# A change to a kernel

A Trainium2 kernel in raw Bass. Each change is traced through the code before it is run; then its result is given, and at the end why.

## The inputs

From the reference program:

~~~python
kernel_name = 'mk_decoder_postln_d1_seqx_r8_0944d7'
~~~

The reference program's inputs, by name, type and shape:

~~~text
x: float32 [4, 256, 256]
ctx_1024: float32 [4, 256, 128]
L0_attn_wq: float32 [256, 256]
L0_attn_bq: float32 [256]
L0_attn_wk: float32 [256, 256]
L0_attn_bk: float32 [256]
L0_attn_wv: float32 [256, 256]
L0_attn_bv: float32 [256]
L0_attn_wg: float32 [256, 256]
L0_attn_bg: float32 [256]
L0_attn_wo: float32 [256, 256]
L0_attn_bo: float32 [256]
L0_attn_gn_w: float32 [256]
L0_attn_gn_b: float32 [256]
L0_attn_gamma: float32 [16]
L0_xattn_in_proj_w: float32 [256, 128]
L0_xattn_conv_w: float32 [256, 4]
L0_xattn_conv_b: float32 [256]
L0_xattn_x_proj_w: float32 [40, 256]
L0_xattn_dt_proj_w: float32 [256, 8]
L0_xattn_dt_proj_b: float32 [256]
L0_xattn_A_log: float32 [256, 16]
L0_xattn_D: float32 [256]
L0_ffn_Wg: float32 [8, 256]
L0_ffn_W1: float32 [896, 256]
L0_ffn_W2: float32 [256, 896]
L0_ffn_W3: float32 [896, 256]
L0_ffn_A1: float32 [8, 32, 256]
L0_ffn_B1: float32 [8, 896, 32]
L0_ffn_A2: float32 [8, 32, 896]
L0_ffn_B2: float32 [8, 256, 32]
L0_ffn_A3: float32 [8, 32, 256]
L0_ffn_B3: float32 [8, 896, 32]
~~~

## The kernel

This version passes the check below. Parts that the changes do not touch are left out, as marked.

~~~python
import concourse.bass as bass
from concourse import mybir
from contextlib import ExitStack
B, S, H = 4, 256, 256
P = 128
NT, NH2 = S // P, H // P
HEADS, DH = 16, 16
GH = P // DH
DI, DS, DR, DC = 256, 16, 8, 4
E, R, F = 8, 32, 896
FM = F // P
EPS = 1e-5
# ... lines 13 to 35 left out
PER_W = 2 * F // BLOCK
# ... lines 37 to 43 stand in the diff
    q_ready=2, qm_ready=2, qd_ready=1, k_ready=2, gate_lin=2, gate_tanh=1, gate_ready=1, v_ready=4, kd_ready=1,
    kv_ready=1, sc_ready=8, av_done=4, gn_step=12, gn_pow=1, ro_lin=2, ro_ready=1, xb_ready=1,
# ... lines 46 to 50 left out
    a2_ready=3, down_done=1, r3_ready=8, r3_pow=1, y_ready=2,
)
GIVEN = ("xs_used", "xsum_ready", "r3_ready", "a2_ready", "xs_ready", "s_ready", "q3_ready", "y_out")
# ... lines 54 to 65 stand in the diff
XF_BANK = [1, 0, 2, 0, 2, 0] + [(m + 1) % 2 for m, _ in MAIN]
XF_BANK_LAST = [1, 0, 2, 0, 2, 2] + [(1, 0, 3, 4)[m % 4] for m, _ in MAIN]
FILLED_LAST = (0, 1, 4, 5)
# ... lines 69 to 88 left out
def decoder_layer(nc, x, xT, ctxT, vec, rows, gamma, wattn, wssm, wdt, wroute, wff, wsp, out):
# ... lines 90 to 94 left out
    with ExitStack() as ctx:
        def sb(name, *shape, dtype=f32):
            return ctx.enter_context(nc.sbuf_tensor(name, list(shape), dtype))
# ... lines 98 to 103 stand in the diff
        bv_row, bo_row = (rows_sb[:, i, :] for i in range(2))
        wattn_sb = sb("wattn_sb", P, 5, 2, H)
        wq, wk, wv, wg, wo = (wattn_sb[:, i] for i in range(5))
# ... lines 107 to 115 left out
        A1, A3, B2 = (ffw(n, 2) for n in ("A1", "A3", "B2"))
        A2, W2 = ffw("A2", FM), ffw("W2", FM)
        def v_(name):
            a, b_ = VEC[name]
            return vec_sb[:, a:b_]
# ... lines 121 to 123 left out
        headavg = sb("headavg", P, P)
        bgh = sb("bgh", P, 2)
# ... lines 126 to 153 left out
        xT_sb = sb("xT_sb", P, 2, S)
        xn_sb = sb("xn_sb", P, NT, H)
        q_sb = sb("q_sb", P, 2, S)
        qm = sb("qm", P, 2, 2, S)
        parity = sb("parity", P, 2)
        qd = sb("qd", P, 2, P)
        kT = sb("kT", P, 2, S)
        fth = sb("fth", P, 2, S)
        glin = fth
        gth = sb("gth", P, 2, S)
        gate = gth
        vpad = sb("vpad", P, NT, 2, H)
        kv = sb("kv", P, 2, P)
        sc = sb("sc", P, 2, 4, P)
        kd = sc[:, 0, 0:2].rearrange("p a i -> p (a i)")
        gst = sb("gst", P, 2, 6)
        gmv = sb("gmv", P, 2, 2)
        geps = sb("geps", P, 2, 2)
        gdev = sb("gdev", P, 2)
        gavg = sb("gavg", P, 2, 2)
        gsq = sb("gsq", P, 2)
        gvar = sb("gvar", P, 2)
# ... lines 176 to 211 left out
        xsum = sb("xsum", P, 2, S)
# ... lines 213 to 229 left out
        r3 = keep
        st3 = sb("st3", P, NT, 6)
        ve3 = sb("ve3", P, NT)
        mv3 = sb("mv3", P, NT, 2)
        rs3 = sb("rs3", P, NT)
        yo = keep
        gen = [ps(f"gen{i}", P, 512) for i in range(2)]
        xf = [ps(f"xf{i}", P, 2, S) for i in range(2)]
# ... lines 238 to 243 stand in the diff
        dub = [brow[:, 0], brow[:, 1], crow[:, 0], crow[:, 1]]
        first_c = am[:].bitcast(f32).rearrange("p a k n t -> p (a k n) t")
        wflat = wsplit[:].rearrange("p q w t f -> p q w (t f)")
# ... lines 247 to 265 stand in the diff
            return ap.rearrange("p (t n) -> p t n", n=n)
        def batches(eng, first, stage):
# ... lines 268 to 272 left out
        def _(sp):
# ... lines 274 to 296 left out
            def feed_forward_weights(piece):
                for name in FF_PIECES[piece]:
                    if name in SPLIT:
# ... lines 300 to 302 left out
                        if i == 3:
                            sp.wait_ge(sem["c_first0"], 16)
                            sp.wait_ge(sem["duT_filled"], 1)
                            sp.wait_ge(sem["bT_filled"], 1)
# ... lines 307 to 311 left out
                            sp.dma_start(raw[i % 2], wsp[i]).then_inc(sem[f"w_raw{i % 2}"], 16)
# ... lines 313 to 323 stand in the diff
                    need(sp, "out_ready", b, max(2 * c - 2, 0))
# ... lines 325 to 336 stand in the diff
            masks()
# ... lines 338 to 343 stand in the diff
            spread(B - 1)
            store(B - 1)
            need(sp, "y_out", B, 0)
        @block.gpsimd
        def _(pool):
# ... lines 349 to 369 left out
            for i in range(6):
                view = spread_raw[:, min(i, 4) * P:(min(i, 4) + 1) * P].rearrange("q (e r) -> q e r", r=R)
                step, base = (-1, -(E * (i // 2) + 4 * (i % 2))) if i < 4 else (0, -(2 * E + i - 4))
# ... lines 373 to 433 left out
            def stage(b, fb, nb):
# ... lines 435 to 449 left out
                for n, (m, k) in enumerate(MAIN):
# ... lines 451 to 462 left out
                    if k == 1:
# ... lines 464 to 467 left out
                        need(pool, "xsum_ready", fb, MAIN[n - 4][0] + 1 if n >= 4 else 0)
# ... lines 469 to 474 stand in the diff
# ... lines 475 to 482 left out
        def _(act):
            act.wait_ge(sem["w_vec"], 16)
            act.activation(nega[:], v_("alog").rearrange("p (j n) -> p j n", j=2), ACT.Exp).then_inc(sem["act_const"], 1)
            act.wait_ge(sem["dve_const"], 3)
            act.wait_ge(sem["pool_const"], 1)
            def decays(b, i):
# ... lines 489 to 492 left out
# ... lines 493 to 499 stand in the diff
                    act.activation(to[:, :, 0:1], mhalf[:].unsqueeze(2), ACT.Copy, scale=0.0)
                for n in range(UN):
                    s_ = c * UN + n
# ... lines 503 to 509 stand in the diff
                g = bank(b, "IN")
                need(act, "drive_ready", b, 0)
                act.activation(xpad[:, :, DC - 1:], g, ACT.Copy).then_inc(sem["conv_in"], 1)
                for j in range(2):
                    act.activation(cv[:, j], g[:, j], ACT.Identity, bias=cbh[:, j:j + 1],
                                   scale=cwh[:, j, DC - 1:DC]).then_inc(sem["conv_in"], 1)
            def conv_tanh(b):
                need(act, "conv_step", b, 6)
                act.activation(cth, cv[:], ACT.Tanh).then_inc(sem["conv_tanh"], 1)
# ... lines 519 to 526 left out
                    act.activation(kT[:, t], g[:, t], ACT.Identity, bias=v_("bk")[:, t:t + 1]).then_inc(sem["k_ready"], 1)
# ... lines 528 to 531 left out
            def positive(b, g):
                for j in range(2):
                    act.activation(dt_pos[:, j], g[:, j], ACT.Relu, bias=v_("dtb")[:, j:j + 1]).then_inc(sem["dt_parts"], 1)
# ... lines 535 to 537 left out
            def softplus_exp(b):
                g = bank(b, "DT")
                for j in range(2):
                    act.activation(dt_abs[:, j], g[:, j], ACT.Abs, bias=v_("dtb")[:, j:j + 1]).then_inc(sem["dt_parts"], 1)
                if b == 0:
                    positive(b, g)
# ... lines 544 to 562 stand in the diff
            def z_columns(b):
                g = bank(b, "Z")
                act.activation(zT[:], g, ACT.Copy, scale=0.5).then_inc(sem["zT_ready"], 1)
            def normed(b, src, dst, ready, done):
                need(act, ready, b, 1)
                for t in range(NT):
                    act.activation(dst[:, t], src[:, t], ACT.Identity, bias=nm[:, t:t + 1], scale=rs[:, t:t + 1]
                                   ).then_inc(sem[done], 1)
            def am_high(fb, which):
                for i in which:
# ... lines 573 to 579 stand in the diff
# ... lines 580 to 591 left out
            def rates(b):
                act.wait_ge(sem["bT_filled"], 1)
                act.activation(bT[:], bT_ps[:, 0, 0:NT * DS].rearrange("p (t n) -> p t n", t=NT), ACT.Copy
                               ).then_inc(sem["bT_ready"], 1)
            def drive_columns(b, c):
                if c == 0:
                    act.wait_ge(sem["bT_ready"], 1)
                    act.wait_ge(sem["duT_filled"], 1)
                need(act, "drive_ready", b, max(2 * c - 2, 0))
                for n in range(c * UN, (c + 1) * UN):
# ... lines 602 to 607 stand in the diff
                    act.activation(rlin[:, t], ret[:, t], ACT.Identity, bias=gshift[:, t:t + 1],
                                   scale=gscale[:, t:t + 1]).then_inc(sem["ro_lin"], 1)
            def z_input(b, r1):
                normed(b, r1, x1, "r1_shift", "x1_ready")
                need(act, "x1_ready", b, 2)
                act.activation(zth[:], x1[:], ACT.Tanh, scale=0.5).then_inc(sem["z_tanh"], 1)
            def first(b, nb):
# ... lines 615 to 641 left out
                for i in range(UNITS):
# ... lines 643 to 646 left out
                    if i == 3:
# ... lines 648 to 653 stand in the diff
# ... lines 654 to 658 left out
            def seam(b, nb):
# ... lines 660 to 665 left out
# ... lines 666 to 671 stand in the diff
                    low_rank(nb)
            def later(b, fb):
# ... lines 674 to 683 left out
                for i in range(2):
# ... lines 685 to 698 stand in the diff
                    need(act, "dt_step", b, 3)
                    start_y(b)
                am_high(fb, (2, 3))
                if b is not None:
                    decays(b, 1)
            def stage(b, fb, nb):
                later(b, fb)
                for n in range(len(MAIN)):
                    need(act, "xf_filled", fb, X_MAIN + n + 1)
# ... lines 708 to 714 stand in the diff
# ... lines 715 to 740 left out
        def _(pe):
            def mm(o, l, r, **kw):
                return pe.matmul(o, l, r, skip_group_check=True, **kw)
            def gen_free(b, i):
                readers = [READ[name] for name in order(b)] + GEN_END
                earlier = [k for k in range(i) if gen_at(b, k) == gen_at(b, i)]
# ... lines 747 to 755 stand in the diff
                    need(pe, "state_ready", b, 0)
# ... lines 757 to 770 left out
            def project(b, name, w):
                g = gen_bank(b, name, S)
                for t in range(2):
# ... lines 774 to 779 stand in the diff
                for j in range(2):
                    last = mm(g[:, j], w_in[:, j * P:(j + 1) * P], ctx_sb[:], start=True, stop=True)
                last.then_inc(sem["gen_filled"], 1)
# ... lines 783 to 787 left out
                last.then_inc(sem["gen_filled"], 1)
# ... lines 789 to 794 left out
                last.then_inc(sem["bT_filled"], 1)
# ... lines 796 to 800 left out
                last.then_inc(sem["duT_filled"], 1)
# ... lines 802 to 804 left out
                    pe.wait_ge(sem["bT_ready"], 1)
# ... lines 806 to 808 left out
                        pe.wait_ge(sem["dub_ready"], NT * (c * UN + s + 1))
# ... lines 810 to 813 left out
            def step_size(b):
# ... lines 815 to 818 left out
                last.then_inc(sem["gen_filled"], 1)
            def token_values(b):
                g = gen_bank(b, "V", H)
                for t in range(NT):
                    for k in range(2):
                        last = mm(g[:, t], xT_sb[:, k, t * P:(t + 1) * P], wv[:, k], start=(k == 0), stop=(k == 1))
# ... lines 825 to 838 stand in the diff
                                  start=(p_ == 0), stop=(p_ == 1))
                last.then_inc(sem["gen_filled"], 1)
            def flip_add(cols, src, first, last):
                for t in range(NT):
                    done = mm(acc[:, t, cols], src[:, t * P:(t + 1) * P], ident[:], is_transpose=True,
# ... lines 844 to 858 left out
            def base(fb, n):
                m, k = MAIN[n]
                xf_free(fb, X_MAIN + n)
                if n == 0:
                    pe.wait_ge(sem["dve_high"], 2 * PER_W)
                    pe.wait_ge(sem["w_low"], 2 * PER_W)
                    need(pe, "xl_ready", fb, 1)
                for half in range(2):
                    for t in range(2):
                        for i, (wp, xp) in enumerate(PARTS):
                            mm(xf[xf_bank(fb, X_MAIN + n)][:, half], wsplit[:, wp, half, t, m * P:(m + 1) * P], x2s[:, xp, t],
                               start=(half == 0 and t == 0 and i == 0), stop=False)
            def hidden(fb, n, based):
                m, k = MAIN[n]
                if k == 1:
                    xf_free(fb, X_MAIN + n)
                o = xf[xf_bank(fb, X_MAIN + n)]
                fs_ = slice(m * P, (m + 1) * P)
                if k == 0 and not based:
                    base(fb, n)
                for half in range(2):
                    if n == 0:
                        pe.wait_ge(sem["act_high"], 2 * PER_W)
                        pe.wait_ge(sem["w_low"], BLOCKS - PER_W + 1)
                        pe.wait_ge(sem["dve_low"], PER_W - 1)
                        need(pe, "aml_ready", fb, half + 1)
                    if n == 2:
                        need(pe, "aml_pool", fb, half + 1)
                    for t in range(2):
                        for wp, xp in PARTS:
                            last = mm(o[:, half], wsplit[:, wp, 2 + half, t, fs_], am[:, xp, 2 * half + k, t], start=False,
                                      stop=(t == 1 and wp == 1))
                last.then_inc(sem["xf_filled"], 1)
# ... lines 892 to 907 left out
            def spread_rows(fb, i):
                xf_free(fb, i)
                for t in range(1 if i == X_RW else 2):
                    last = mm(xf[xf_bank(fb, i)][:, t], spreadw[:, 2 * (i - X_MK) + t], rtT[:], start=True, stop=True)
                last.then_inc(sem["xf_filled"], 1)
# ... lines 913 to 928 stand in the diff
            def values(b, r):
                t = r // 2
                need(pe, "sc_ready", b, 2 * r + 2)
                if r == 0:
# ... lines 933 to 939 stand in the diff
                        for k in range(2):
                            w = 2 * (r % 2) + k
                            last = mm(ret[32 * w:32 * w + 32, t, cs],
                                      vpad[:, chunk, p_, t * P + 32 * w:t * P + 32 * w + 32], sc[:, k, 2 * chunk + p_],
                                      start=(t == 0 and chunk == 0 and p_ == 0), stop=(p_ == 1 and chunk == 0))
                if r % 2 == 1:
# ... lines 946 to 948 left out
# ... lines 949 to 974 stand in the diff
                last.then_inc(sem["gen_filled"], 1)
            def expert_inputs(half, w):
                for t in range(2):
                    for k in range(2):
                        last = mm(a2p[half][:, t], w[:, k, t * P:(t + 1) * P], x2T[:, k], start=(k == 0), stop=(k == 1))
                last.then_inc(sem["a_filled"], 1)
            def first(b, nb):
# ... lines 982 to 999 left out
                for i in range(UNITS):
# ... lines 1001 to 1013 left out
                    if i == 6:
# ... lines 1015 to 1026 stand in the diff
                xf_free(fb, X_X2)
# ... lines 1028 to 1048 left out
            def seam(b, fb, nb):
# ... lines 1050 to 1066 left out
                else:
                    pe.wait_ge(sem["dub_ready"], NT * DS)
# ... lines 1069 to 1073 left out
                        end_sum(fb)
# ... lines 1075 to 1104 stand in the diff
                    if n == len(MAIN) - 1:
                        shrink(fb, n - LAG)
                    if b is not None and 1 <= n <= 4:
# ... lines 1108 to 1114 stand in the diff
                            if MAIN[n - LAG][0] == 0:
# ... lines 1116 to 1143 left out
        def _(dve):
# ... lines 1145 to 1157 left out
            dve.tensor_scalar(bgh[:], v_("bg"), 0.5, None, ALU.mult).then_inc(dc, 1)
            dve.tensor_scalar(cwh[:].rearrange("p j k -> p (j k)"), v_("cw"), 0.5, None, ALU.mult).then_inc(dc, 1)
            dve.tensor_scalar(cbh[:], v_("cb"), 0.5, None, ALU.mult).then_inc(dc, 1)
            dve.wait_ge(sem["act_const"], 1)
            dve.tensor_scalar(nega[:], nega[:], -1.0, None, ALU.mult).then_inc(dc, 1)
            dve.wait_ge(dc, 4)
# ... lines 1164 to 1169 stand in the diff
                need(dve, "conv_in", b, 3)
                for k in range(DC - 1):
                    for j in range(2):
# ... lines 1173 to 1175 left out
                        dve.scalar_tensor_tensor(cv[:, j], xpad[:, j, k:k + S], cwh[:, j, k:k + 1], cv[:, j],
# ... lines 1177 to 1183 stand in the diff
                    for p_ in range(2):
                        dve.tensor_tensor(pairs(vpad[:, t, p_])[:, :, p_], pairs(g[:, t])[:, :, p_],
                                          pairs(bv_row)[:, :, p_], ALU.add).then_inc(sem["v_ready"], 1)
            def token_keys(b):
                g = bank(b, "KN", H)
                heads = lambda ap: ap.rearrange("p (h d) -> p h d", d=DH)
                dve.tensor_tensor(heads(kd), heads(g[:, 0]), dmask[:, :, P - 1:P].broadcast_to([P, HEADS, DH]), ALU.mult
                                  ).then_inc(sem["kd_ready"], 1)
# ... lines 1192 to 1199 left out
            def step_sum(b):
                need(dve, "dt_step", b, 2)
                need(dve, "dt_log", b, 1)
                dve.tensor_tensor(dt_w[:], dt_w[:], dt_ln[:], ALU.add).then_inc(sem["dt_step"], 1)
                need(dve, "dt_step", b, 3)
                need(dve, "dt_parts", b, 4)
                dve.tensor_tensor(delta[:], dt_w[:], dt_pos[:], ALU.add).then_inc(sem["dt_step"], 1)
            def chunk_state(b):
                g = bank(b, "KV", P)
                dve.tensor_tensor(kv[:], g[:, 0:2], headblk[:].unsqueeze(1).broadcast_to([P, 2, P]), ALU.mult
# ... lines 1210 to 1216 stand in the diff
                need(dve, "drive_ready", b, i + 1)
                drive, rate = flat(ring[:, i % RING]), flat(decay_of(b, i))
                dve.tensor_tensor_scan(rate if i in BANKED else drive, rate, drive, 0.0,
                                       ALU.mult, ALU.add).then_inc(sem["state_ready"], 1)
            def times_c(b, i):
# ... lines 1222 to 1225 left out
                unit = ring[:, i % RING]
# ... lines 1227 to 1236 stand in the diff
                for i in which:
# ... lines 1238 to 1254 left out
            def norm_apply(b, src, mv_, rs_, dst, pow_, done):
                need(dve, pow_, b, 1)
                for t in range(NT):
                    dve.tensor_scalar(dst[:, t], src[:, t], mv_[:, t, 0:1], rs_[:, t:t + 1], ALU.subtract, ALU.mult
                                      ).then_inc(sem[done], 1)
# ... lines 1260 to 1267 left out
            def first(b, nb):
# ... lines 1269 to 1282 left out
                for i in range(UNITS):
# ... lines 1284 to 1297 left out
                        group_scale(b)
# ... lines 1299 to 1308 stand in the diff
                crossed(b)
# ... lines 1310 to 1325 left out
            def later(b, fb):
# ... lines 1327 to 1330 left out
                if fb > 0:
# ... lines 1332 to 1344 stand in the diff
# ... lines 1345 to 1350 left out
                if b is not None:
# ... lines 1352 to 1357 stand in the diff
                    dve.bn_stats(gst[:, t], ret[:, t]).then_inc(sem["gn_step"], 1)
                need(dve, "gn_step", b, 2)
                dve.memset(geps[:, :, 1], EPS).then_inc(sem["gn_step"], 1)
# ... lines 1361 to 1376 stand in the diff
                need(dve, "gn_step", b, 10)
                dve.tensor_tensor(gms[:], gscale[:], gavg[:, :, 0], ALU.mult).then_inc(sem["gn_step"], 1)
                need(dve, "gn_step", b, 11)
                dve.tensor_tensor(gshift[:], v_("gnb"), gms[:], ALU.subtract).then_inc(sem["gn_step"], 1)
            def attended(b, r1):
                g = bank(b, G_OUT, H)
                need(dve, "xb_ready", b, 1)
                dve.tensor_tensor(r1[:], g, xb[:], ALU.add).then_inc(sem["r1_ready"], 1)
# ... lines 1385 to 1545 left out
~~~

## The check

Each version is built for the chip and then run in the instruction-level simulator with its race detector on. The run must end, and the outputs must be finite and agree with the reference within bounds. A version can fail by a data race, a semaphore race, a deadlock, NaN or inf, wrong values, a read of memory that it has not written, or a refusal by the build. The simulator fills memory that was never written with NaN and refuses most reads of bytes that still belong to an earlier tile.

## Change 1, to the kernel above

~~~diff
--- before.py
+++ after.py
@@ -37,7 +37,6 @@
 FF_PIECES = [("W1",), ("W3",), ("B3",), ("A1", "A3"), ("A2",), ("W2",), ("B2",)]
 PER = dict(
     x_in=16, xn_in=16, ctx_in=16, bc_out=16, b_in0=64, b_in1=64, c_in0=64, c_in1=64, y_out=16,
-    gen_filled=21,
     conv_in=3, conv_step=6, conv_tanh=1, u_ready=1, dbl_ready=1, dt_parts=4, dt_exp=1, dt_log=1, dt_step=4,
     du_ready=1, decay_ready=2 * DS, drive_ready=UNITS, state_ready=UNITS, out_ready=UNITS,
     y_init=2, y_part=UNITS + 1, zT_ready=1,
@@ -54,12 +53,17 @@
 READ = dict(IN=("conv_in", 3), Q=("q_ready", 2), K=("k_ready", 2), V=("v_ready", 4), DBL=("dbl_ready", 1),
             KN=("kd_ready", 1), DT=("dt_parts", 4), GATE=("gate_lin", 2), KV=("kv_ready", 1))
 FIRST = ("IN", "Q", "DBL", "DT", "K", "V", "KN", "GATE", "KV")
-LATER = ("IN", "Q", "DBL", "DT", "K", "V", "KN", "GATE", "KV")
+SECOND = ("IN", "Q", "DBL", "DT", "K", "V", "KN", "KV")
+LATER = ("IN", "Q", "DBL", "DT", "KN", "KV")
 GEN_END = [("sc_ready", i + 1) for i in range(8)] + [("gn_step", 6), ("gn_step", 9), ("r1_ready", 1), ("zT_ready", 1)]
-G_SC = len(LATER)
-(G_MEAN, G_VAR, G_OUT, G_Z) = range(G_SC + 8, G_SC + 12)
+G_MEAN, G_VAR, G_OUT, G_Z = range(8, 12)
 def order(b):
-    return FIRST if b == 0 else LATER
+    return (FIRST, SECOND, LATER, LATER)[b]
+def g_sc(b):
+    return len(order(b))
+GEN_BASE = [sum(len(order(k)) + len(GEN_END) for k in range(b)) for b in range(B + 1)]
+SPARES = [("K", 3), ("G", 3), ("V", 3), ("K", 2), ("G", 2), ("V", 2)]
+SPARE_STEP = {6: 0, 8: 1, 9: 2, 10: 3, 11: 4, 12: 5}
 MAIN = [(0, 0), (1, 0), (0, 1), (1, 1), (2, 0), (3, 0), (2, 1), (3, 1), (4, 0), (5, 0), (4, 1), (5, 1), (6, 0), (6, 1)]
 XF = [("xl_ready", 1), ("lg_ready", 1), ("rtT_ready", 1), ("mk_ready", 1), ("mk_ready", 2), ("rw_ready", 1)] + [("q3_ready", n + 1) for n in range(len(MAIN))]
 X_X2, X_LG, X_RT, X_MK, X_MD, X_RW, X_MAIN = range(7)
@@ -98,6 +102,9 @@
         def ps(name, *shape):
             return ctx.enter_context(nc.psum_tensor(name, list(shape), f32))
         pow_dram = nc.dram_tensor("pow_dram", (HEADS, SKEW, 2 * P), f32, kind="Internal").ap()
+        k_dram = nc.dram_tensor("k_dram", (2, P, 2, S), f32, kind="Internal").ap()
+        g_dram = nc.dram_tensor("g_dram", (2, P, 2, S), f32, kind="Internal").ap()
+        v_dram = nc.dram_tensor("v_dram", (2, P, NT, 2, H), f32, kind="Internal").ap()
         bc_dram = nc.dram_tensor("bc_dram", (B, 2 * DS, S), f32, kind="Internal").ap()
         vec_sb = sb("vec_sb", P, NVEC)
         rows_sb = sb("rows_sb", P, 2, H)
@@ -238,6 +245,9 @@
         a2p = [ps(f"a2p{i}", P, 2, S) for i in range(2)]
         ret = ps("ret", P, 2, S)
         acc = ps("acc", P, 2, S)
+        spare_x = {b: sc[:, i].rearrange("p h i -> p (h i)").rearrange("p (k t) -> p k t", k=2) for i, b in enumerate((3, 2))}
+        spare_ps = [gen[1][:].rearrange("p (t n) -> p t n", n=S), ret]
+        spare_k, spare_g = qm[:, 0], qm[:, 1]
         xf += [acc] + [g[:].rearrange("p (t n) -> p t n", n=S) for g in gen]
         duT, bT_ps = a2p[0], a2p[1]
         drives = [xf[0], xf[1], a2p[1]]
@@ -247,19 +257,33 @@
         sem = {n: ctx.enter_context(nc.semaphore(n)) for n in PER}
         for n in ("w_vec", "w_rows", "w_gamma", "w_attn", "w_ssm", "w_dt", "w_route", "w_ff", "pow_out", "mask_in",
                   "pool_const", "dve_const", "act_const", "pow_step", "spread_const", "w_raw0", "w_raw1", "w_rawb", "act_high", "dve_high", "w_low", "dve_low", "c_first0", "c_first1",
-                  "bT_filled", "bT_ready", "duT_filled", "dub_ready"):
+                  "bT_filled", "bT_ready", "duT_filled", "dub_ready",
+                  "gen_filled", "g1_filled", "x_spare2", "x_spare3", "spare_filled", "spare_k_ready", "spare_g_ready",
+                  "spare_v_ready", "k_out", "g_out", "v_out", "k_back", "g_back", "v_back"):
             sem[n] = ctx.enter_context(nc.semaphore(n))
         block = ctx.enter_context(nc.Block())
         def raw_block(w, c):
             return b3_raw[c][:, 0:BLOCK] if w == 3 else raw[w % 2][:, c * BLOCK:(c + 1) * BLOCK]
         def gen_at(b, i):
-            return i % 2 if b == 0 or i < G_SC + 8 else 0
+            return i % 2 if i < g_sc(b) + 8 else 0
+        def glin_of(b):
+            return fth if b < 2 else xsum
         def decay_of(b, i):
             return v3(gen[1][:], S) if b > 0 and i in BANKED else decay[:, SLOT.get(i, i % 2) if b > 0 else i % 2]
         def need(eng, name, b, n):
-            value = b * PER[name] + n
+            value = (GEN_BASE[b] if name == "gen_filled" else b * PER[name]) + n
             if value > 0:
                 eng.wait_ge(sem[name], value + (name in GIVEN))
+        def keys_in(eng, b):
+            if b < 2:
+                need(eng, "k_ready", b, 2)
+            else:
+                eng.wait_ge(sem["k_back"], 16 * (b - 1))
+        def values_in(eng, b):
+            if b < 2:
+                need(eng, "v_ready", b, 4)
+            else:
+                eng.wait_ge(sem["v_back"], 16 * (b - 1))
         def of(ap, b):
             return ap[b]
         def v3(ap, n):
@@ -313,11 +337,41 @@
                     else:
                         a, z = FFW[name]
                         sp.dma_start(wff_sb[:, a:z], wff[:, a:z]).then_inc(sem["w_ff"], 16)
+            def spare_inputs():
+                need(sp, "av_done", 0, 4)
+                for b in (3, 2):
+                    sp.dma_start(spare_x[b], of(xT, b)).then_inc(sem[f"x_spare{b}"], 16)
+            def spill():
+                for i, (kind, b) in enumerate(SPARES):
+                    turn = i // 3 + 1
+                    if kind == "K":
+                        sp.wait_ge(sem["spare_k_ready"], 2 * turn)
+                        sp.dma_start(k_dram[b - 2], spare_k).then_inc(sem["k_out"], 16)
+                    elif kind == "G":
+                        sp.wait_ge(sem["spare_g_ready"], 2 * turn)
+                        sp.dma_start(g_dram[b - 2], spare_g).then_inc(sem["g_out"], 16)
+                    else:
+                        sp.wait_ge(sem["spare_v_ready"], 4 * turn)
+                        sp.dma_start(v_dram[b - 2], vpad[:]).then_inc(sem["v_out"], 16)
+            def values_back(b):
+                need(sp, "av_done", b - 1, 4)
+                sp.wait_ge(sem["v_out"], 32)
+                sp.dma_start(vpad[:], v_dram[b - 2]).then_inc(sem["v_back"], 16)
+            def keys_back(b):
+                need(sp, "gen_filled", b - 1, g_sc(b - 1) + G_Z + 1)
+                sp.wait_ge(sem["k_out"], 32)
+                sp.dma_start(kT[:], k_dram[b - 2]).then_inc(sem["k_back"], 16)
+            def gates_back(b):
+                need(sp, "a_filled", b - 1, 2)
+                sp.wait_ge(sem["g_out"], 32)
+                sp.dma_start(xsum[:], g_dram[b - 2]).then_inc(sem["g_back"], 16)
             def spread(b):
                 need(sp, "dbl_ready", b, 1)
                 sp.dma_start(of(bc_dram, b), dbl[DR:, :]).then_inc(sem["bc_out"], 16)
                 need(sp, "bc_out", b, 16)
                 for c in range(DS // UN):
+                    if c == 2 and b >= 2:
+                        gates_back(b)
                     need(sp, "drive_ready", b, max(2 * c - 2, 0))
                     sp.dma_start(brow[:, c % 2], of(bc_dram, b)[c * UN:(c + 1) * UN].partition_broadcast(P)
                                  ).then_inc(sem[f"b_in{c % 2}"], 16)
@@ -325,12 +379,15 @@
                     sp.dma_start(crow[:, c % 2], of(bc_dram, b)[DS + c * UN:DS + (c + 1) * UN].partition_broadcast(P)
                                  ).then_inc(sem[f"c_in{c % 2}"], 16)
             def reload(b):
-                need(sp, "gen_filled", b - 1, LATER.index("IN") + 1)
+                need(sp, "gen_filled", b - 1, order(b - 1).index("IN") + 1)
                 sp.dma_start(ctx_sb[:], of(ctxT, b)).then_inc(sem["ctx_in"], 16)
-                need(sp, "gen_filled", b - 1, LATER.index("GATE") + 1)
+                need(sp, "gen_filled", b - 1, order(b - 1).index(("GATE", "V", "Q")[b - 1]) + 1)
                 sp.dma_start(xT_sb[:], of(xT, b)).then_inc(sem["x_in"], 16)
                 need(sp, "r1_ready", b - 1, 1)
                 sp.dma_start(xn_sb[:], of(x, b)).then_inc(sem["xn_in"], 16)
+                if b >= 2:
+                    values_back(b)
+                    keys_back(b)
             def store(fb):
                 need(sp, "y_ready", fb, 2)
                 sp.dma_start(of(out, fb), yo[:]).then_inc(sem["y_out"], 16)
@@ -338,6 +395,8 @@
             for piece in range(len(FF_PIECES)):
                 feed_forward_weights(piece)
             reload(1)
+            spare_inputs()
+            spill()
             for b in range(1, B - 1):
                 spread(b)
                 reload(b + 1)
@@ -469,6 +528,8 @@
                         pool.tensor_tensor(xs[:, n % 4], fq[:, m % 2], ratioT[:], ALU.mult).then_inc(sem["xs_ready"], 1)
                         early = MAIN.index((m, 0))
                         need(pool, "xs_ready", fb, m + 1)
+                        if b is not None and m == 0:
+                            need(pool, "gate_ready", b, 1)
                         if b is not None and m == 2:
                             need(pool, "av_done", b, 4)
                         pool.tensor_tensor(xsums[m], xs[:, early % 4], xs[:, n % 4], ALU.add
@@ -493,7 +554,7 @@
                 if b == 0 or i not in BANKED:
                     need(act, "state_ready", b, {9: 4, 12: 5, 14: 10}.get(i, max(i - 1, 0)) if b > 0 else max(i - 1, 0))
                 elif i == BANKED[0]:
-                    need(act, "sc_ready", b, 7)
+                    need(act, "sc_ready", b, 8)
                 else:
                     need(act, "out_ready", b, max(k for k in BANKED if k < i) + 1)
                 if b > 0 and i in BANKED:
@@ -503,7 +564,7 @@
                     act.activation(to[:, n, 1:], delta[:, j, 1:], ACT.Exp, scale=nega[:, j, s_:s_ + 1]
                                    ).then_inc(sem["decay_ready"], 1)
             def bank(b, name):
-                i = G_Z if name == "Z" else order(b).index(name)
+                i = g_sc(b) + G_Z if name == "Z" else order(b).index(name)
                 need(act, "gen_filled", b, i + 1)
                 return v3(gen[gen_at(b, i)][:], S)
             def conv_input(b):
@@ -544,19 +605,23 @@
                 need(act, "dt_parts", b, 2)
                 act.activation(dt_e, dt_abs[:], ACT.Exp, scale=-1.0).then_inc(sem["dt_exp"], 1)
             def softplus_log(b):
-                g = bank(b, "DT")
                 need(act, "dt_exp", b, 1)
                 act.activation(dt_ln[:], dt_e, ACT.Ln, bias=1.0).then_inc(sem["dt_log"], 1)
-                if b > 0:
-                    positive(b, g)
             def gate_linear(b):
-                g = bank(b, "GATE")
+                if b == 0:
+                    g = bank(b, "GATE")
+                else:
+                    g = ret
+                    act.wait_ge(sem["g1_filled"], 1)
                 for t in range(2):
                     act.activation(glin[:, t], g[:, t], ACT.Identity, bias=bgh[:, t:t + 1], scale=0.5
                                    ).then_inc(sem["gate_lin"], 1)
             def gate_tanh(b):
-                need(act, "gate_lin", b, 2)
-                act.activation(gth[:], glin[:], ACT.Tanh).then_inc(sem["gate_tanh"], 1)
+                if b < 2:
+                    need(act, "gate_lin", b, 2)
+                else:
+                    act.wait_ge(sem["g_back"], 16 * (b - 1))
+                act.activation(gth[:], glin_of(b)[:], ACT.Tanh).then_inc(sem["gate_tanh"], 1)
             def start_y(b):
                 for j in range(2):
                     act.activation(yT[:, j], u[:, j], ACT.Copy, scale=v_("D")[:, j:j + 1]).then_inc(sem["y_init"], 1)
@@ -573,7 +638,11 @@
                     need(act, "am_ready", fb, i + 1)
                     act.activation(am[:, 0, AM_ORDER[i]], am_full[:, AM_ORDER[i]], ACT.Copy).then_inc(sem["amh_ready"], 1)
             def masked(b, t):
-                need(act, "gen_filled", b - 1, G_SC + 8)
+                if b > 0:
+                    need(act, "gen_filled", b - 1, g_sc(b - 1) + 8)
+                if b == 1 and t == 0:
+                    act.wait_ge(sem["k_out"], 32)
+                    act.wait_ge(sem["g_out"], 32)
                 need(act, "q_ready", b, t + 1)
                 for a in range(2):
                     last = act.activation(qm[:, t, a], q_sb[:, t], ACT.Copy, scale=parity[:, a:a + 1])
@@ -602,6 +671,24 @@
                     for t in range(NT):
                         act.activation(dub[n % 4][:, t], duT[:, t], ACT.Copy, scale=bT[:, t, n:n + 1]
                                        ).then_inc(sem["dub_ready"], 1)
+            def spare(s):
+                kind, b = SPARES[s]
+                turn = s // 3
+                act.wait_ge(sem["spare_filled"], s + 1)
+                g = spare_ps[s % 2]
+                if kind == "K":
+                    need(act, "gen_filled", 0, g_sc(0) + 8)
+                    if turn:
+                        act.wait_ge(sem["k_out"], 16)
+                    for t in range(2):
+                        act.activation(spare_k[:, t], g[:, t], ACT.Identity, bias=v_("bk")[:, t:t + 1]
+                                       ).then_inc(sem["spare_k_ready"], 1)
+                else:
+                    if turn:
+                        act.wait_ge(sem["g_out"], 16)
+                    for t in range(2):
+                        act.activation(spare_g[:, t], g[:, t], ACT.Identity, bias=bgh[:, t:t + 1], scale=0.5
+                                       ).then_inc(sem["spare_g_ready"], 1)
             def norm_lin(b):
                 need(act, "gn_step", b, 12)
                 for t in range(2):
@@ -648,6 +735,8 @@
                         fetch(2)
                     if i == 7:
                         norm_lin(b)
+                    if i - 1 in SPARE_STEP and SPARES[SPARE_STEP[i - 1]][0] != "V":
+                        spare(SPARE_STEP[i - 1])
                     if i == 13:
                         z_input(b, first_r1)
                     if i in HIGH_ACT:
@@ -666,6 +755,8 @@
                 act.activation(x2s[:, 0], xf[XF_BANK[X_X2]][:], ACT.Copy).then_inc(sem["x2T_ready"], 1)
                 if nb is not None:
                     queries(nb)
+                    if b == 0:
+                        gate_linear(nb)
                 need(act, "lg_ready", b, 1)
                 act.activation(le[:], lg[:], ACT.Exp).then_inc(sem["lg_exp"], 1)
                 if nb is not None:
@@ -685,14 +776,18 @@
                     need(act, "xf_filled", fb, X_MK + i + 1)
                     act.activation(mkT[:, i], xf[XF_BANK[X_MK + i]][:], ACT.Copy).then_inc(sem["mk_ready"], 1)
                 if b is not None:
+                    positive(b, bank(b, "DT"))
+                if b == 1:
                     keys(b)
-                am_high(fb, (0, 1))
+                if b is None or b == 1:
+                    am_high(fb, (0, 1))
                 need(act, "xf_filled", fb, X_RW + 1)
                 need(act, "xs_ready", fb, 0)
                 act.activation(ratioT[:], xf[xf_bank(fb, X_RW)][:, 0], ACT.Copy).then_inc(sem["rw_ready"], 1)
+                if b is not None and b > 1:
+                    am_high(fb, (0, 1))
                 if b is not None:
                     masked(b, 1)
-                    gate_linear(b)
                     gate_tanh(b)
                     decays(b, 0)
                 if b is not None:
@@ -708,7 +803,7 @@
                     need(act, "s_ready", fb, max(n - 1, 0))
                     if b is None and n >= 2:
                         need(act, "q3_ready", fb, n - 1)
-                    if n == 0 and b is not None:
+                    if n == 0 and b == 1:
                         need(act, "gate_ready", b, 1)
                     act.activation(fth[:, n % 2], xf[xf_bank(fb, X_MAIN + n)][:, 0], ACT.Tanh, scale=0.5
                                    ).then_inc(sem["th_ready"], 1)
@@ -747,9 +842,8 @@
                 if earlier:
                     name, n = readers[earlier[-1]]
                     need(pe, name, b, n)
-                elif b == 1:
-                    last = max(k for k in range(len(readers)) if k % 2 == i % 2)
-                    need(pe, readers[last][0], b, 0)
+                elif b == 1 and gen_at(b, i) == 1:
+                    pe.wait_ge(sem["spare_g_ready"], 4)
                 elif gen_at(b, i) == 0:
                     need(pe, "zT_ready", b, 0)
                 else:
@@ -774,6 +868,33 @@
                     for k in range(2):
                         last = mm(g[:, t], w[:, k, t * P:(t + 1) * P], xT_sb[:, k], start=(k == 0), stop=(k == 1))
                 last.then_inc(sem["gen_filled"], 1)
+            def spare(s):
+                kind, b = SPARES[s]
+                if s < 2:
+                    need(pe, "sc_ready", 0, 8)
+                    need(pe, "ro_lin", 0, 2 * s)
+                elif SPARES[s - 2][0] == "K":
+                    pe.wait_ge(sem["spare_k_ready"], 2 * ((s - 2) // 3 + 1))
+                elif SPARES[s - 2][0] == "G":
+                    pe.wait_ge(sem["spare_g_ready"], 2 * ((s - 2) // 3 + 1))
+                else:
+                    pe.wait_ge(sem["spare_v_ready"], 4 * ((s - 2) // 3 + 1))
+                pe.wait_ge(sem[f"x_spare{b}"], 16)
+                g = spare_ps[s % 2]
+                for t in range(2):
+                    for k in range(2):
+                        if kind == "V":
+                            last = mm(g[:, t], spare_x[b][:, k, t * P:(t + 1) * P], wv[:, k], start=(k == 0), stop=(k == 1))
+                        else:
+                            last = mm(g[:, t], (wk if kind == "K" else wg)[:, k, t * P:(t + 1) * P], spare_x[b][:, k],
+                                      start=(k == 0), stop=(k == 1))
+                last.then_inc(sem["spare_filled"], 1)
+            def second_gate():
+                pe.wait_ge(sem["spare_v_ready"], 8)
+                for t in range(2):
+                    for k in range(2):
+                        last = mm(ret[:, t], wg[:, k, t * P:(t + 1) * P], xT_sb[:, k], start=(k == 0), stop=(k == 1))
+                last.then_inc(sem["g1_filled"], 1)
             def context(b):
                 need(pe, "ctx_in", b, 16)
                 g = gen_bank(b, "IN", S)
@@ -825,14 +946,14 @@
                 last.then_inc(sem["gen_filled"], 1)
             def token_keys(b):
                 g = gen_bank(b, "KN", H)
-                need(pe, "k_ready", b, 2)
+                keys_in(pe, b)
                 for t in range(2):
                     last = pe.transpose(g[:, 0, t * P:(t + 1) * P], kT[:, t, 0:P], ident[:])
                 last.then_inc(sem["gen_filled"], 1)
             def chunk_state(b):
                 g = gen_bank(b, "KV", P)
                 need(pe, "kd_ready", b, 1)
-                need(pe, "v_ready", b, 4)
+                values_in(pe, b)
                 for t in range(2):
                     for p_ in range(2):
                         last = mm(g[:, t], kd[:, t * P:(t + 1) * P], vpad[:, 0, p_, t * P:(t + 1) * P],
@@ -913,16 +1034,16 @@
             def scores(b, r):
                 t = r // 2
                 if r == 0:
-                    need(pe, "k_ready", b, 2)
+                    keys_in(pe, b)
                 need(pe, "qm_ready", b, t + 1)
                 for k in range(2):
-                    gen_free(b, G_SC + 2 * r + k)
+                    gen_free(b, g_sc(b) + 2 * r + k)
                 for chunk in range(2):
                     cs = slice(chunk * P, (chunk + 1) * P)
                     for k in range(2):
                         i, w = 2 * r + k, 2 * (r % 2) + k
                         rows = slice(32 * w, 32 * w + 32)
-                        done = mm(gen[(G_SC + i) % 2][:, chunk * S:(chunk + 1) * S].rearrange("p (a i) -> p a i", a=2),
+                        done = mm(gen[gen_at(b, g_sc(b) + i)][:, chunk * S:(chunk + 1) * S].rearrange("p (a i) -> p a i", a=2),
                                   kT[rows, t, cs], qm[rows, t, :, cs], start=True, stop=True)
                         if chunk == 1:
                             done.then_inc(sem["gen_filled"], 1)
@@ -933,7 +1054,9 @@
                     need(pe, "ro_lin", b, 0)
                     if b > 1:
                         need(pe, "r3_ready", b - 2, 2)
-                    need(pe, "v_ready", b, 4)
+                    if b == 1:
+                        need(pe, "gate_lin", b, 2)
+                    values_in(pe, b)
                 for chunk in range(2):
                     cs = slice(chunk * P, (chunk + 1) * P)
                     for p_ in range(2):
@@ -949,26 +1072,26 @@
                     last = mm(ret[:, t, P:], kv[:, t], qd[:, t], start=False, stop=True)
                 last.then_inc(sem["av_done"], 1)
             def token_z(b):
-                gen_free(b, G_Z)
+                gen_free(b, g_sc(b) + G_Z)
                 need(pe, "r2_ready", b, 1)
-                g = v3(gen[gen_at(b, G_Z)][:], H)
+                g = v3(gen[gen_at(b, g_sc(b) + G_Z)][:], H)
                 for t in range(NT):
                     for j in range(2):
                         last = pe.transpose(g[:, t, j * P:(j + 1) * P], zs[:, j, t * P:(t + 1) * P], ident[:])
                 last.then_inc(sem["gen_filled"], 1)
             def group_mean(b):
-                gen_free(b, G_MEAN)
+                gen_free(b, g_sc(b) + G_MEAN)
                 need(pe, "gn_step", b, 5)
-                mm(gen[gen_at(b, G_MEAN)][:, 0:4], headavg[:], gmv[:].rearrange("p t s -> p (t s)"), start=True, stop=True
+                mm(gen[gen_at(b, g_sc(b) + G_MEAN)][:, 0:4], headavg[:], gmv[:].rearrange("p t s -> p (t s)"), start=True, stop=True
                    ).then_inc(sem["gen_filled"], 1)
             def group_var(b):
-                gen_free(b, G_VAR)
+                gen_free(b, g_sc(b) + G_VAR)
                 need(pe, "gn_step", b, 8)
-                mm(gen[gen_at(b, G_VAR)][:, 0:2], headavg[:], gsq[:], start=True, stop=True).then_inc(sem["gen_filled"], 1)
+                mm(gen[gen_at(b, g_sc(b) + G_VAR)][:, 0:2], headavg[:], gsq[:], start=True, stop=True).then_inc(sem["gen_filled"], 1)
             def attention_out(b):
-                gen_free(b, G_OUT)
+                gen_free(b, g_sc(b) + G_OUT)
                 need(pe, "ro_ready", b, 1)
-                g = v3(gen[gen_at(b, G_OUT)][:], H)
+                g = v3(gen[gen_at(b, g_sc(b) + G_OUT)][:], H)
                 for t in range(NT):
                     for k in range(2):
                         last = mm(g[:, t], ro[:, k, t * P:(t + 1) * P], wo[:, k], start=(k == 0), stop=(k == 1))
@@ -1015,12 +1138,15 @@
                         group_var(b)
                     if i == 9:
                         attention_out(b)
+                    if i in SPARE_STEP:
+                        spare(SPARE_STEP[i])
                     if i == 14:
                         token_z(b)
                 context(nb)
                 add_states(b, UNITS - 1)
                 need(pe, "x_in", nb, 16)
                 project(nb, "Q", wq)
+                second_gate()
                 seam(b, None, None)
                 low_rank(nb)
             def flip_x2(fb):
@@ -1075,30 +1201,38 @@
             def later(b, fb):
                 if b is not None:
                     step_size(b)
-                expert_inputs(1, A3)
+                if b is None or b == 1:
+                    expert_inputs(1, A3)
                 xf_free(fb, X_RT)
                 need(pe, "rt_step", fb, 16)
                 for n in range(NT):
                     last = mm(xf[XF_BANK[X_RT]][0:NR, 0, n * P:(n + 1) * P], rt[:, n], ident[:], start=True, stop=True)
                 last.then_inc(sem["xf_filled"], 1)
-                base(fb, 0)
+                if b is None or b == 1:
+                    base(fb, 0)
+                else:
+                    expert_inputs(1, A3)
                 need(pe, "rtT_ready", fb, 1)
                 spread_rows(fb, X_MK)
                 spread_rows(fb, X_MD)
-                if b is not None:
+                if b == 1:
                     project(b, "K", wk)
                     token_values(b)
                     token_keys(b)
+                elif b is None:
+                    base(fb, 1)
                 else:
-                    base(fb, 1)
+                    base(fb, 0)
+                    token_keys(b)
                 spread_rows(fb, X_RW)
                 if b is None:
                     for n in FILLED_LAST[2:]:
                         base(fb, n)
                 if b is not None:
-                    project(b, "GATE", wg)
                     chunk_state(b)
                     scores(b, 0)
+                    if b > 1:
+                        base(fb, 1)
             def stage(b, fb, nb):
                 later(b, fb)
                 for n in range(len(MAIN)):
@@ -1108,7 +1242,7 @@
                         values(b, n - 1)
                     if b is not None and 1 <= n < 4:
                         scores(b, n)
-                    hidden(fb, n, n == 0 or b is None and n in FILLED_LAST)
+                    hidden(fb, n, n == 0 or n == 1 and fb > 0 or b is None and n in FILLED_LAST)
                     if n >= LAG:
                         shrink(fb, n - LAG + (n == len(MAIN) - 1))
                         if b is None and MAIN[n - LAG][1] == 1:
@@ -1164,6 +1298,8 @@
             def bank(b, i, n):
                 if isinstance(i, str):
                     i = order(b).index(i)
+                else:
+                    i = g_sc(b) + i
                 need(dve, "gen_filled", b, i + 1)
                 return v3(gen[gen_at(b, i)][:], n)
             def conv(b):
@@ -1177,7 +1313,19 @@
                                                  ALU.mult, ALU.add).then_inc(sem["conv_step"], 1)
                 need(dve, "conv_tanh", b, 1)
                 dve.scalar_tensor_tensor(u[:], cth, 1.0, cv[:], ALU.add, ALU.mult).then_inc(sem["u_ready"], 1)
+            def spare_values(s):
+                dve.wait_ge(sem["spare_filled"], s + 1)
+                need(dve, "av_done", 0, 4)
+                if s > 3:
+                    dve.wait_ge(sem["v_out"], 16)
+                pairs = lambda ap: ap.rearrange("p (w a d) -> p w a d", a=2, d=DH)
+                for t in range(NT):
+                    for p_ in range(2):
+                        dve.tensor_tensor(pairs(vpad[:, t, p_])[:, :, p_], pairs(spare_ps[s % 2][:, t])[:, :, p_],
+                                          pairs(bv_row)[:, :, p_], ALU.add).then_inc(sem["spare_v_ready"], 1)
             def token_values(b):
+                if b == 1:
+                    dve.wait_ge(sem["v_out"], 32)
                 g = bank(b, "V", H)
                 pairs = lambda ap: ap.rearrange("p (w a d) -> p w a d", a=2, d=DH)
                 for t in range(NT):
@@ -1210,7 +1358,7 @@
                                   ).then_inc(sem["kv_ready"], 1)
             def gate_silu(b):
                 need(dve, "gate_tanh", b, 1)
-                dve.scalar_tensor_tensor(gate[:], gth[:], 1.0, glin[:], ALU.add, ALU.mult).then_inc(sem["gate_ready"], 1)
+                dve.scalar_tensor_tensor(gate[:], gth[:], 1.0, glin_of(b)[:], ALU.add, ALU.mult).then_inc(sem["gate_ready"], 1)
             def scan(b, i):
                 flat = lambda ap: ap.rearrange("p n t -> p (n t)")
                 need(dve, "decay_ready", b, UN * (MADE.index(i) + 1))
@@ -1227,10 +1375,10 @@
                 dve.tensor_tensor(unit, decay_of(b, i) if i in BANKED else unit, crow[:, c % 2], ALU.mult
                                   ).then_inc(sem["out_ready"], 1)
             def decayed(b, i):
-                need(dve, "gen_filled", b, G_SC + i + 1)
+                need(dve, "gen_filled", b, g_sc(b) + i + 1)
                 need(dve, "av_done", b, i // 2)
                 dve.tensor_tensor(sc[:, i % 2].rearrange("p (c a) i -> p c a i", c=2),
-                                  gen[(G_SC + i) % 2][:].rearrange("p (c a i) -> p c a i", c=2, a=2),
+                                  gen[gen_at(b, g_sc(b) + i)][:].rearrange("p (c a i) -> p c a i", c=2, a=2),
                                   dmask[:, 2 * i:2 * i + 2].unsqueeze(1).broadcast_to([P, 2, 2, P]),
                                   ALU.mult).then_inc(sem["sc_ready"], 1)
             def masked_inputs(fb, which):
@@ -1299,10 +1447,12 @@
                     if i in HIGH_DVE:
                         split_high(*HIGH_DVE[i])
                     if i == 11:
+                        spare_values(2)
                         attended(b, first_r1)
                     if i == 12:
                         norm_shift(b, mv, rs, nm, "r1_pow", "r1_shift")
                 z_gate(b)
+                spare_values(5)
                 for c in range(1, PER_W):
                     split_low(2, c)
                 need(dve, "decay_ready", b, 2 * DS)
@@ -1332,13 +1482,14 @@
                     norm_stats(fb - 1, r3, st3, mv3, ve3, "r3_ready", 2)
                 if b is not None:
                     step_sum(b)
-                if fb > 0:
+                if fb > 0 and b is None:
                     norm_apply(fb - 1, r3, mv3, rs3, yo, "r3_pow", "y_ready")
                 need(dve, "a_filled", fb, 2)
                 dve.wait_ge(sem["w_low"], BLOCKS - PER_W + 1)
                 masked_inputs(fb, (0, 1))
-                if b is not None:
+                if b == 1:
                     token_values(b)
+                if b is not None:
                     token_keys(b)
                 for i in range(2):
                     need(dve, "amh_ready", fb, i + 1)
@@ -1352,6 +1503,8 @@
                     decayed(b, 0)
                     decayed(b, 1)
                     gate_silu(b)
+                if fb > 0 and b is not None:
+                    norm_apply(fb - 1, r3, mv3, rs3, yo, "r3_pow", "y_ready")
             def group_stats(b):
                 need(dve, "av_done", b, 4)
                 for t in range(2):
@@ -1361,16 +1514,16 @@
                 for t in range(2):
                     dve.bn_aggr(gmv[:, t], gst[:, t]).then_inc(sem["gn_step"], 1)
             def group_mean(b):
-                need(dve, "gen_filled", b, G_MEAN + 1)
-                dve.tensor_tensor(gavg[:], gen[gen_at(b, G_MEAN)][:, 0:4].rearrange("p (t s) -> p t s", t=2), geps[:],
+                need(dve, "gen_filled", b, g_sc(b) + G_MEAN + 1)
+                dve.tensor_tensor(gavg[:], gen[gen_at(b, g_sc(b) + G_MEAN)][:, 0:4].rearrange("p (t s) -> p t s", t=2), geps[:],
                                   ALU.add).then_inc(sem["gn_step"], 1)
                 need(dve, "gn_step", b, 6)
                 dve.tensor_tensor(gdev[:], gmv[:, :, 0], gavg[:, :, 0], ALU.subtract).then_inc(sem["gn_step"], 1)
                 need(dve, "gn_step", b, 7)
                 dve.tensor_tensor(gsq[:], gdev[:], gdev[:], ALU.mult).then_inc(sem["gn_step"], 1)
             def group_var(b):
-                need(dve, "gen_filled", b, G_VAR + 1)
-                dve.tensor_tensor(gvar[:], gen[gen_at(b, G_VAR)][:, 0:2], gavg[:, :, 1], ALU.add).then_inc(sem["gn_step"], 1)
+                need(dve, "gen_filled", b, g_sc(b) + G_VAR + 1)
+                dve.tensor_tensor(gvar[:], gen[gen_at(b, g_sc(b) + G_VAR)][:, 0:2], gavg[:, :, 1], ALU.add).then_inc(sem["gn_step"], 1)
             def group_scale(b):
                 need(dve, "gn_pow", b, 1)
                 dve.tensor_tensor(gscale[:], grs[:], v_("gnw"), ALU.mult).then_inc(sem["gn_step"], 1)
~~~

### Trace

Step 1. Hunks in order.
- Constants: `gen_filled` leaves `PER`; `SECOND`, a shorter `LATER`, `g_sc`, `GEN_BASE`, `SPARES` and `SPARE_STEP` arrive.
- DRAM tensors `k_dram`, `g_dram`, `v_dram` are added.
- `spare_x` (views of `sc`), `spare_ps` (`gen[1]`, `ret`), `spare_k` and `spare_g` (halves of `qm`) are added.
- New semaphores `x_spare2/3`, `spare_*`, `*_out`, `*_back`, `g1_filled`; `gen_at`, `need`, `keys_in` and `values_in` change.
- SP: `spare_inputs`, `spill`, the `*_back` loads, new waits in `reload`, and a new call order.
- Pool: one `gate_ready` wait.
- ACT: the `sc_ready` 8 wait, `bank`, `gate_linear`, `gate_tanh`, `masked`, `spare`, and moved `positive` and `am_high`.
- PE: `gen_free`, `spare`, `second_gate`, renumbered banks, reordered `later`.
- DVE: `spare_values`, `glin_of`, renumbering, moved `norm_apply`.

Step 2. Numbering. `len(order(b))` is 9, 8, 6, 6 and `GEN_END` has 12 entries, so `GEN_BASE` is [0, 21, 41, 59, 77]. For b = 0 the scores are indices 9 to 16. The old `G_MEAN` was 9+8 = 17 and is now g_sc 9 + 8 = 17. `gen_at(0, 17)` was 1 and is now 0, since 17 < 17 is false. The four tail fills of batch 0 therefore all use `gen[0]`, and `gen_free` takes the last earlier fill of the same bank: index 16 (`sc_ready` 8) for `G_MEAN`, then 17, 18, 19 in turn. DVE's `bank` adds g_sc for integers, and ACT's `bank` does so for "Z". The two sides agree.

Step 3. `gen[1]` as `spare_ps[0]`. Is its last batch-0 reader done before `spare(0)` writes? The last fill of bank 1 is index 15, and `need(pe, "sc_ready", 0, 8)` covers its read. `ret` as `spare_ps[1]` waits `ro_lin` 2*1 = 2, which follows `gn_step` 12 and so follows the `bn_stats` reads. Both banks are free when written.

Step 4. `sc` as `spare_x`. The loads wait `need(sp, "av_done", 0, 4)`, so the value matmuls of batch 0 have read `sc`. The matmul operand is a 512-element view of `sc[:, i]` split as (k 2, t 256), which matches `xT`. The shapes hold.

Step 5. When does SP issue those loads? The SP program ends with `reload(1)`, `spare_inputs()`, `spill()`, in that order. `reload(1)` waits for `gen_filled` 1, issues `ctx_sb`, waits for `order(0).index("GATE")` + 1 = 8, issues `xT_sb`, and then executes `need(sp, "r1_ready", b - 1, 1)`. The value is 0 * PER + 1 = 1, and `r1_ready` is not in `GIVEN`, so it is a real wait for 1. Only after it come the `xn_sb` load and then `spare_inputs`. The branch `if b >= 2` is skipped. The question is whether `r1_ready` can reach 1 before `x_spare3` is loaded.

Step 6. Who raises `r1_ready`? The printed increment is in DVE's `attended`: `dve.tensor_tensor(r1[:], g, xb[:], ALU.add).then_inc(sem["r1_ready"], 1)`, with `g = bank(b, G_OUT, H)`. That waits for `gen_filled` at 9 + 10 + 1 = 20, the fill made by PE's `attention_out`.

Step 7. PE order in `first(0, 1)`. The loop runs i = 0 to `UNITS` - 1. At i = 6 the lines end with `if i in SPARE_STEP: spare(SPARE_STEP[i])`, which is `spare(0)`, with SPARES[0] = ("K", 3). It waits `sc_ready` 8, `ro_lin` 0 (no wait), then `pe.wait_ge(sem["x_spare3"], 16)`. The call `attention_out(b)` stands under `if i == 9`, three units later in the same instruction stream. PE issues in its own program order, and the one reordering the Trainium skill's TensorE page gives is LDWEIGHTS pulled ahead of matmuls; a wait blocks what follows. Thus PE stays at i = 6 until `x_spare3` reaches 16.

Step 8. The chain closes on itself. PE at i = 6 waits for `x_spare3`. Its only printed writer is `sp.dma_start(spare_x[b], of(xT, b)).then_inc(sem[f"x_spare{b}"], 16)` on SP, behind SP's `r1_ready` wait of 1. `r1_ready` needs `attended`, which needs `gen_filled` 20, which needs `attention_out` at i = 9, behind PE's wait. The DMA semaphore starts at 0, and no other increment of it is printed.

Step 9. Does DVE give a second cycle? At i = 11 the new line `spare_values(2)` stands in front of `attended(b, first_r1)`. It waits `spare_filled` 3, made by PE's `spare(2)` at i = 9, which itself needs `x_spare3`. Even if PE's `attention_out` were ahead of `spare`, `attended` would still sit behind data that SP loads only after `attended`. The cycle is doubled.

Step 10. Could a different DMA queue issue the spare loads? The function uses `sp.dma_start` and is called in the SP body once, after `reload(1)`. The left-out SP lines lie before these calls or inside other functions. The call list itself is printed whole, so the order stands.

Step 11. Could `r1_ready` be raised elsewhere in batch 0? `GEN_END` names ("r1_ready", 1) as the reader of `G_OUT`, and `token_z`'s `gen_free` relies on that meaning. An early increment would break that bank guard; none is printed.

Step 12. Remaining places, briefly. `masked(1, 0)` waits `k_out` and `g_out` 32, so `qm` is not overwritten before the spill. DVE's `token_values(1)` waits `v_out` 32 before rewriting `vpad`. `second_gate` waits `spare_v_ready` 8, which frees `ret` after the last V spare (s = 5 uses `spare_ps[1]`). `values(1, 0)` waits `gate_lin` 2, so `ret` is read first. For b = 2, `k_back` needs 16 and for b = 3, 32, matching one load each. ACT's `BANKED` decays moved to `sc_ready` 8, since with g_sc 8 or 6 the last bank-1 score is the eighth. These are ordered, but execution does not get to them.

Step 13. Weighing. The cycle of steps 5 to 9 depends on no timing: every schedule reaches PE at i = 6 and SP at `r1_ready` with neither able to move, in batch 0. No race or wrong value is seen earlier. The forecast is that the run hangs with PE on `x_spare3`, SP on `r1_ready`, and DVE starved behind them.

Verdict before the run: it deadlocks (chance of passing: 4 in 100).

### Result

The version deadlocked.

~~~text
DeadlockException: Deadlock detected!
simulate(): machine quiescent with 49 timeline(s) still parked — deadlock:
  core 0 I-104: parked on SemWait { wait: SyncWait { sync_type: semaphore, id: 143, ant_name: Some("r1_ready"), wait_mode: sem_ge_imm, wait_value: Some(1), wait_reg: None }, receive_overhead_ns: 0 }
  core 0 I-1776: parked on SemWait { wait: SyncWait { sync_type: semaphore, id: 210, ant_name: Some("x_spare3"), wait_mode: sem_ge_imm, wait_value: Some(16), wait_reg: None }, receive_overhead_ns: 29 }
  core 0 I-358: parked on SemWait { wait: SyncWait { sync_type: semaphore, id: 121, ant_name: Some("state_ready"), wait_mode: sem_ge_imm, wait_value: Some(10), wait_reg: None }, receive_overhead_ns: 35 }
~~~

## Trying a fix

Step 8 found this fault: I-104 is SP on `r1_ready` 1 inside `reload(1)`, and I-1776 is PE on `x_spare3` 16. The spare loads and the first three stores must precede that wait. I-358, `state_ready` 10, likely starves behind them.

~~~diff
--- before.py
+++ after.py
@@ -342,6 +342,6 @@
                 for b in (3, 2):
                     sp.dma_start(spare_x[b], of(xT, b)).then_inc(sem[f"x_spare{b}"], 16)
-            def spill():
-                for i, (kind, b) in enumerate(SPARES):
+            def spill(start):
+                for i, (kind, b) in list(enumerate(SPARES))[start:start + 3]:
                     turn = i // 3 + 1
                     if kind == "K":
@@ -384,4 +384,7 @@
                 need(sp, "gen_filled", b - 1, order(b - 1).index(("GATE", "V", "Q")[b - 1]) + 1)
                 sp.dma_start(xT_sb[:], of(xT, b)).then_inc(sem["x_in"], 16)
+                if b == 1:
+                    spare_inputs()
+                    spill(0)
                 need(sp, "r1_ready", b - 1, 1)
                 sp.dma_start(xn_sb[:], of(x, b)).then_inc(sem["xn_in"], 16)
@@ -396,6 +399,5 @@
                 feed_forward_weights(piece)
             reload(1)
-            spare_inputs()
-            spill()
+            spill(3)
             for b in range(1, B - 1):
                 spread(b)
~~~

SP now loads both spare inputs after `av_done` 4, which does not need PE's unit 6 wait, and stores K3, G3 and V3 before `r1_ready`. DVE raises `r1_ready` directly after `spare_values(2)`, so V3's store adds no cycle. The second three stores follow `xn_sb`. Counts and guards stay unchanged. The risk is a fault in the reordered later batches, such as the moved `positive`, which the early hang hid and which rests partly on left-out lines. Chance of passing: 70 in 100.

The patched version passed the check.

The pass confirms that the printed cycle is gone and that the order of loads and stores satisfies the simulator; it was not run on a chip. The patch cures the fault and keeps every spare. SP now issues the `xn_sb` load behind the issue of the two spare loads and the first three stores, and so behind the waits in front of them; it does not wait there for those stores to end. The printed cycle asks only that the spare loads stand in front of the `r1_ready` wait. That the first three stores must precede it too, as the try says, is not shown: it turns on left-out lines, and the split of `spill` was not tested alone. The words on `state_ready` 10 guess at left-out lines.

## Why change 1 failed

An engine's later instructions sit behind its wait, as the code's instruction streams show; a load in that engine's stream that another engine needs before it can make that wait come true has to be issued in front of it. Before the change PE had no wait for a spare load between the scores and `attention_out`, so SP could stand on `r1_ready` without harm.

A chip would be harmed too: the Trainium skill's page on debugging hangs lists an unsatisfiable set of semaphore waits as a cause (not run).

The trace in hindsight. The forecast was right. Steps 5 to 8 decided it, and the message prints both waits of the cycle. Step 9's second path, through `spare_values(2)`, agrees with the code. The base list [0, 21, 41, 59, 77] and the fill count 20 recount correctly. One statement in step 5 is false: the SP program does not end with `reload(1)`, `spare_inputs()`, `spill()`, since the printed call list goes on with `spread`, `reload` and `store` calls and a last wait on `y_out`. Their order before those lines is right, so the verdict is not touched. Step 11's "none is printed" leaves left-out lines open, and the parked wait on `r1_ready` 1 settles that it never rose. The patched version supports the waits listed in step 12 in the simulator only. The trace did not predict the third parked wait, `state_ready` 10.

To carry over. When a change adds loads to one engine's program and makes another engine wait for them, follow every wait standing before those loads back to its producer and check that none lies behind the new wait.
